# A change to a kernel

A Trainium2 kernel in Tile. Each change is traced through the code before it is run; then its result is given, and at the end why.

## The reference

~~~python
import numpy as np
import jax
import jax.numpy as jnp
def _softmax(x, axis=-1):
    return jax.nn.softmax(x, axis=axis)
def _gelu(x):
    return jax.nn.gelu(x, approximate=True)
def _silu(x):
    return jax.nn.silu(x)
def _sigmoid(x):
    return jax.nn.sigmoid(x)
def _layernorm(x, axis=-1, eps=1e-05):
    m = jnp.mean(x, axis=axis, keepdims=True)
    v = jnp.var(x, axis=axis, keepdims=True)
    return (x - m) / jnp.sqrt(v + eps)
def _scatter_add(tgt, idx, src, axis=0):
    return tgt.at[idx].add(src)
def _segment_sum(src, seg, n):
    return jax.ops.segment_sum(src, seg, n)
kernel_name = 'mk_pixart_seq_d1_seqx_r4_8f379d'
def setup_inputs(seed: int=0):
    np.random.seed(seed)
    _w = jnp.asarray
    def _rec_inputs():
        import jax
        import jax.numpy as jnp
        _rk = jax.random.key(seed)
        x = -0.0003929 + 0.9999 * jax.random.normal(jax.random.fold_in(_rk, 1), (8, 512, 256), jnp.float32)
        _lenS = 512 - jax.random.randint(jax.random.fold_in(_rk, 7), (8,), 0, max(1, 512 // 4) + 1, jnp.int32)
        _lenS2 = 64 - jax.random.randint(jax.random.fold_in(_rk, 8), (8,), 0, max(1, 64 // 4) + 1, jnp.int32)
        cond_1024 = 0.00782532 + 1.00527 * jax.random.normal(jax.random.fold_in(_rk, 11), (8, 256), jnp.float32)
        _ctx_1024P = jax.random.normal(jax.random.fold_in(_rk, 12), (8, 16, 256), jnp.float32)
        _ctx_1024c = jax.random.dirichlet(jax.random.fold_in(_rk, 512), 0.3 * jnp.ones((16,), jnp.float32), (8, 64))
        _ctx_1024t = jnp.einsum('bsk,bkd->bsd', _ctx_1024c, _ctx_1024P)
        _ctx_1024t = _ctx_1024t * jax.lax.rsqrt(jnp.mean(jnp.square(_ctx_1024t)) + 1e-12) * 0.953939
        ctx_1024 = -0.000761806 + 0.999296 * (_ctx_1024t + 0.3 * jax.random.normal(jax.random.fold_in(_rk, 612), (8, 64, 256), jnp.float32))
        return (x, cond_1024, ctx_1024)
    x, cond_1024, ctx_1024 = _rec_inputs()
    def _L0_xcond_setup():
        import jax, jax.numpy as jnp
        import numpy as np
        H = 256
        RH = 2 * H
        E = 3
        B, T, P = (8, 512, 64)
        LN_EPS = 1e-05
        def _layer_norm(x, gamma, beta):
            mu = jnp.mean(x, axis=-1, keepdims=True)
            var = jnp.mean(jnp.square(x - mu), axis=-1, keepdims=True)
            return (x - mu) * jax.lax.rsqrt(var + LN_EPS) * gamma + beta
        key = jax.random.key(seed)
        ks = jax.random.split(key, 24)
        s = lambda fan_in: 1.0 / np.sqrt(fan_in)
        inp = {'mix_hidden_states': jax.random.normal(ks[0], (B, T, H), jnp.float32), 'global_anchor': jax.random.normal(ks[1], (B, H), jnp.float32), 'prototype_bank': jax.random.normal(ks[2], (B, P, H), jnp.float32), 'ln_gamma': jnp.ones((H,), jnp.float32), 'ln_beta': jnp.zeros((H,), jnp.float32), 'Wq': jax.random.normal(ks[3], (H, H), jnp.float32) * s(H), 'Wk': jax.random.normal(ks[4], (H, H), jnp.float32) * s(H), 'Wv': jax.random.normal(ks[5], (H, H), jnp.float32) * s(H), 'router_W': jax.random.normal(ks[6], (3 * H, E), jnp.float32) * s(3 * H), 'router_b': jnp.zeros((E,), jnp.float32), 'e_w1': jax.random.normal(ks[7], (E, 3 * H, RH), jnp.float32) * s(3 * H), 'e_b1': jnp.zeros((E, RH), jnp.float32), 'e_w2': jax.random.normal(ks[8], (E, RH, H), jnp.float32) * s(RH), 'e_b2': jnp.zeros((E, H), jnp.float32), 'gate_w1': jax.random.normal(ks[9], (3 * H, H), jnp.float32) * s(3 * H), 'gate_b1': jnp.zeros((H,), jnp.float32), 'gate_w2': jax.random.normal(ks[10], (H, H), jnp.float32) * s(H), 'gate_b2': jnp.zeros((H,), jnp.float32), 'out_w': jax.random.normal(ks[11], (H, H), jnp.float32) * s(H), 'out_b': jnp.zeros((H,), jnp.float32)}
        return inp
    _L0_xcond_all = _L0_xcond_setup()
    _L0_xcond_in = {k: v for k, v in _L0_xcond_all.items() if k in ('ln_gamma', 'ln_beta', 'Wq', 'Wk', 'Wv', 'router_W', 'router_b', 'e_w1', 'e_b1', 'e_w2', 'e_b2', 'gate_w1', 'gate_b1', 'gate_w2', 'gate_b2', 'out_w', 'out_b')}
    del _L0_xcond_all
    return {'x': x, 'cond_1024': cond_1024, 'ctx_1024': ctx_1024, 'L0_xcond_ln_gamma': _L0_xcond_in['ln_gamma'], 'L0_xcond_ln_beta': _L0_xcond_in['ln_beta'], 'L0_xcond_Wq': _L0_xcond_in['Wq'], 'L0_xcond_Wk': _L0_xcond_in['Wk'], 'L0_xcond_Wv': _L0_xcond_in['Wv'], 'L0_xcond_router_W': _L0_xcond_in['router_W'], 'L0_xcond_router_b': _L0_xcond_in['router_b'], 'L0_xcond_e_w1': _L0_xcond_in['e_w1'], 'L0_xcond_e_b1': _L0_xcond_in['e_b1'], 'L0_xcond_e_w2': _L0_xcond_in['e_w2'], 'L0_xcond_e_b2': _L0_xcond_in['e_b2'], 'L0_xcond_gate_w1': _L0_xcond_in['gate_w1'], 'L0_xcond_gate_b1': _L0_xcond_in['gate_b1'], 'L0_xcond_gate_w2': _L0_xcond_in['gate_w2'], 'L0_xcond_gate_b2': _L0_xcond_in['gate_b2'], 'L0_xcond_out_w': _L0_xcond_in['out_w'], 'L0_xcond_out_b': _L0_xcond_in['out_b']}
def reference(x, cond_1024, ctx_1024, L0_xcond_ln_gamma, L0_xcond_ln_beta, L0_xcond_Wq, L0_xcond_Wk, L0_xcond_Wv, L0_xcond_router_W, L0_xcond_router_b, L0_xcond_e_w1, L0_xcond_e_b1, L0_xcond_e_w2, L0_xcond_e_b2, L0_xcond_gate_w1, L0_xcond_gate_b1, L0_xcond_gate_w2, L0_xcond_gate_b2, L0_xcond_out_w, L0_xcond_out_b):
    import jax
    import jax.numpy as jnp
    def _L0_xcond_ref(mix_hidden_states, global_anchor, prototype_bank, ln_gamma, ln_beta, Wq, Wk, Wv, router_W, router_b, e_w1, e_b1, e_w2, e_b2, gate_w1, gate_b1, gate_w2, gate_b2, out_w, out_b):
        import jax, jax.numpy as jnp
        import numpy as np
        H = 256
        RH = 2 * H
        E = 3
        B, T, P = (8, 512, 64)
        LN_EPS = 1e-05
        def _layer_norm(x, gamma, beta):
            mu = jnp.mean(x, axis=-1, keepdims=True)
            var = jnp.mean(jnp.square(x - mu), axis=-1, keepdims=True)
            return (x - mu) * jax.lax.rsqrt(var + LN_EPS) * gamma + beta
        x = mix_hidden_states
        nx = _layer_norm(x, ln_gamma, ln_beta)
        q = nx @ Wq
        k = prototype_bank @ Wk
        v = prototype_bank @ Wv
        scores = jnp.einsum('bth,bph->btp', q, k) * H ** (-0.5)
        weights = jax.nn.softmax(scores, axis=-1)
        evidence = jnp.einsum('btp,bph->bth', weights, v)
        anchor = jnp.broadcast_to(global_anchor[:, None, :], nx.shape)
        combined = jnp.concatenate([nx, evidence, anchor], axis=-1)
        router_logits = combined @ router_W + router_b
        router_probs = jax.nn.softmax(router_logits, axis=-1)
        h = jax.nn.silu(jnp.einsum('btc,ecr->bter', combined, e_w1) + e_b1)
        expert_out = jnp.einsum('bter,erh->bteh', h, e_w2) + e_b2
        routed = jnp.sum(expert_out * router_probs[..., None], axis=-2)
        g = jax.nn.sigmoid(jax.nn.silu(combined @ gate_w1 + gate_b1) @ gate_w2 + gate_b2)
        refined_delta = g * (routed @ out_w + out_b)
        return x + refined_delta
    x = _L0_xcond_ref(x, cond_1024, ctx_1024, L0_xcond_ln_gamma, L0_xcond_ln_beta, L0_xcond_Wq, L0_xcond_Wk, L0_xcond_Wv, L0_xcond_router_W, L0_xcond_router_b, L0_xcond_e_w1, L0_xcond_e_b1, L0_xcond_e_w2, L0_xcond_e_b2, L0_xcond_gate_w1, L0_xcond_gate_b1, L0_xcond_gate_w2, L0_xcond_gate_b2, L0_xcond_out_w, L0_xcond_out_b)
    return x
_drawn_inputs = setup_inputs
def setup_inputs(seed=0):
    import zlib
    import numpy as np
    out = dict(_drawn_inputs(seed))
    spreads = {'L0_xcond_ln_gamma': (1.0, 0.2),
     'L0_xcond_ln_beta': (0.0, 0.622),
     'L0_xcond_router_b': (0.0, 0.8),
     'L0_xcond_e_b1': (0.0, 0.41),
     'L0_xcond_e_b2': (0.0, 0.1),
     'L0_xcond_gate_b1': (0.0, 0.8),
     'L0_xcond_gate_b2': (0.0, 0.8),
     'L0_xcond_out_b': (0.0, 0.1)}
    factors = {}
    for name, (base, spread) in spreads.items():
        noise = np.random.default_rng([zlib.crc32(name.encode()), seed]).standard_normal(out[name].shape)
        drawn = base * np.exp(spread * noise) if base else spread * noise
        out[name] = jnp.asarray(drawn.astype(out[name].dtype))
    for name, factor in factors.items():
        out[name] = (out[name] * factor).astype(out[name].dtype)
    return out
~~~

## The kernel

This version passes the check below. Parts that the changes do not touch are left out, as marked.

~~~python
from contextlib import ExitStack
import concourse.bass as bass
import concourse.tile as tile
from concourse import mybir
from concourse.masks import make_identity
from concourse._compat import with_exitstack
F32 = mybir.dt.float32
AF = mybir.ActivationFunctionType
ALU = mybir.AluOpType
AX = mybir.AxisListType
PSUM = bass.MemoryType.PSUM
@with_exitstack
# ... lines 13 to 36 left out
):
    nc = tc.nc
    P = 128
    B, T, H = x.shape
    CT = context.shape[1]
    E, C3, RH = e_w1.shape
    KH = H // P
    NT = T // P
    RC = RH // P
# ... lines 46 to 49 left out
    ED = E - 1
    NP = B // 2
    LN_EPS = 1e-5
    SCALE = float(H) ** -0.5
    const = ctx.enter_context(tc.tile_pool(name="const", bufs=1))
    dram = ctx.enter_context(tc.tile_pool(name="dram", bufs=2, space=bass.MemoryType.DRAM))
    setup = ctx.enter_context(tc.tile_pool(name="setup", bufs=2))
    xpool = ctx.enter_context(tc.tile_pool(name="xpool", bufs=2))
    npool = ctx.enter_context(tc.tile_pool(name="npool", bufs=2))
    work = ctx.enter_context(tc.tile_pool(name="work", bufs=2))
    hpool = ctx.enter_context(tc.tile_pool(name="hpool", bufs=1))
# ... lines 61 to 63 left out
    def bank(i, name):
        ps = psum.tile([P, 512], F32, tag=f"b{i}", name=name)
        bank_of[ps.name] = i
        return ps
    def spares(*banks):
        spare[:] = banks
    def misc(name):
# ... lines 71 to 78 stand in the diff
    behind_t = const.tile([P, 1], F32, tag="behind_t", name="behind_t")
    def gpsimd_behind(column):
        nc.gpsimd.tensor_copy(behind_t, column)
# ... lines 82 to 84 left out
    TB = 32
    NH = T // 2
    NJ = NH // TB
    SIDES = [(i, h) for i in range(2) for h in range(2)]
# ... lines 89 to 92 left out
        lo = h * NH + a * P
# ... lines 94 to 102 left out
    def load_x_blocks(b):
        S["xb", b] = xpool.tile([P, KH, T], F32, tag="xb", name=f"xb_{b}")
        load_blocks([S["xb", b][:, k, :] for k in range(KH)], x[b], 5 if b == B - 2 else 0)
    def rows_of(w):
# ... lines 107 to 126 stand in the diff
    rw, rw2, m0, rw_all, gamma_all = (
        scr[:, NL : NL + 3 * KH * E].rearrange("p (k e) -> p k e", e=E),
        scr[:, NL + P : NL + P + KH * TB].rearrange("p (k e) -> p k e", e=TB),
        scr[:, NL + 2 * P : NL + 2 * P + KH * B],
        scr[:, NL + 4 * P : NL + 4 * P + H * E].rearrange("p (d e) -> p d e", e=E),
# ... lines 132 to 141 left out
    for src, n in (
        (e_b1.rearrange("e (c p) -> (e c) p", p=P), NE),
        (gate_b1.rearrange("(c p) -> c p", p=P), KH),
        (ln_gamma.rearrange("(c p) -> c p", p=P), KH),
        (ln_beta.rearrange("(c p) -> c p", p=P), KH),
        (gate_b2.rearrange("(c p) -> c p", p=P), KH),
# ... lines 148 to 168 left out
    S1, S2, S4 = range(3)
    def load_first(g, part):
        src, n = (e_w1[g], RH) if g < E else (gate_w1, H)
        lo = part * KH
# ... lines 173 to 178 left out
        src = e_w1[g] if g < E else gate_w1
        nc.sync.dma_start(wa[g], rows_of(src[anchor, :]))
    def combine(a, sums, add):
        (a11, a12), (a21, a22) = a
        s1, s2, s4 = sums
# ... lines 184 to 209 left out
    QB = 32
# ... lines 211 to 229 left out
        for _ in range(n):
# ... lines 231 to 272 left out
        ps = bank(1, "ps_kq").rearrange("p (m n) -> p m n", n=H)
# ... lines 274 to 282 left out
        ps = bank(1 - m, f"ps_m_{m}")
# ... lines 284 to 290 left out
        first = m0[:, m * B : (m + 1) * B]
# ... lines 292 to 299 left out
        ps = bank(1, "ps_rb")
# ... lines 301 to 309 left out
        dst = rrow.rearrange("e (i j) -> e j i", i=2)
        src = ps[:ED, :B].rearrange("e (j i) -> e j i", i=2)
        nc.scalar.activation(dst, src, AF.Identity, bias=rb_c[:, 0:1])
# ... lines 313 to 323 left out
    def spread_router_bias():
        for i in range(2):
            nc.gpsimd.dma_start(
                rbias[row_half(i), :, :].rearrange("p j e -> p (j e)"),
                rbd[i].rearrange("j e -> (j e)").partition_broadcast(CT),
            )
# ... lines 330 to 343 stand in the diff
    abias = const.tile([P, NCH, B], F32, tag="abias", name="abias")
    ar = {}
    def turned(ps, rows_of_k, weights, first):
# ... lines 347 to 355 left out
        ps = bank(3, "ps_ar_e")[:, : KH * QB]
# ... lines 357 to 360 left out
        ps = bank(7, "ps_ar")
# ... lines 362 to 364 left out
        blocks = work.tile([P, KH, T], F32, tag="xg", name="ar_blocks", bufs=1)[:, 0, :]
# ... lines 366 to 370 left out
    def anchor_columns(g):
        n = RC if g < E else KH
        cs = slice(g * RC, g * RC + n)
        nc.vector.tensor_tensor(
            abias[:, cs, :],
            ar[g].rearrange("p (c b) -> p c b", b=QB)[:, :, :B],
            b1_c[:, cs].unsqueeze(2).to_broadcast([P, n, B]),
            ALU.add,
# ... lines 379 to 384 stand in the diff
    ow_sb = const.tile([P, KH, H], F32, tag="ow_sb", name="ow_sb")
    gw2_sb = const.tile([P, KH, H], F32, tag="gw2_sb", name="gw2_sb")
    gw2s = const.tile([P, 3, P], F32, tag="gw2s", name="gw2s")
    w2 = {}
    def load_blocks(dst, src, halved=0):
        for k, plane in enumerate(dst):
            for i in range(P // TB):
                lo = k * P + i * TB
                n = NH if k * (P // TB) + i < halved else T
                for t in range(0, T, n):
                    nc.sync.dma_start(
                        plane[i * TB : (i + 1) * TB, t : t + n].rearrange("r (j c) -> r j c", c=TB),
# ... lines 397 to 412 stand in the diff
        if u == 0:
            w2["T"] = [
                work.tile([P, T], F32, tag="r22", name="w2T_0", bufs=1),
                work.tile([P, 2, NJ, TB], F32, tag="w", name="w2T_1", bufs=1).rearrange(
# ... lines 417 to 423 left out
    def second_layer(u):
        e, i = u // 2, 2 * (u % 2)
        ps = bank((4, 6, 7, 3)[u % 4], f"ps_w2o_{u}")
        for d in range(2):
            for k in range(KH):
                c = k * H + d * P
                nc.tensor.matmul(
                    ps[:, d * H : (d + 1) * H], w2["T"][u % 2][:, c : c + P], ow_sb[:, k, :],
                    start=(k == 0), stop=(k == KH - 1),
                )
        c = e * RC + i
# ... lines 435 to 440 stand in the diff
            [[a[:, :, k, i, :] for k in range(2)] for i in range(2)],
            [w2s[:, s, e * RC // 2 : (e + 1) * RC // 2, :] for s in (S1, S2, S4)],
# ... lines 443 to 451 left out
    S = {}
# ... lines 453 to 502 left out
        sums = lg[:, 2, a * NT : (a + 1) * NT]
# ... lines 504 to 524 left out
        xg = work.tile([P, KH, T], F32, tag="xg", name=f"xg_{b}", bufs=1)
# ... lines 526 to 528 left out
        xg = S.pop(("xg", b))
# ... lines 530 to 534 left out
    def combine_x(j, engine, ts=range(4)):
        b11, b21, b12, b22 = (S["nxT", 2 * j + i][:, k, :] for i in range(2) for k in range(KH))
        if 0 in ts:
            S["T", j] = work.tile([P, 3, T], F32, tag="T", name=f"T_{j}", bufs=1)
        t1, t2, t4 = (S["T", j][:, i, :] for i in range(3))
        t3 = b12
        for i, (dst, p, q) in enumerate(((t1, b12, b11), (t2, b22, t1), (t3, b22, b12), (t4, b21, t2))):
# ... lines 542 to 544 left out
        ps = misc(f"ps_s_{j}")
# ... lines 546 to 557 left out
        ps = S.pop(("ps_s", j))
# ... lines 559 to 636 left out
    def spread_probabilities(j):
        n = E * NJ
        prT = work.tile([P, TB], F32, tag="prT", name=f"prT_{j}", bufs=1)
        nc.vector.transpose(prT, pr)
        pd = dram.tile([len(SIDES), E * NH], F32, tag="pd", name=f"pd_{j}")
        for q, (i, h) in enumerate(SIDES):
# ... lines 643 to 654 stand in the diff
        if ("vw", j) not in S and j > JS:
            S["vw", j] = w1[:, KH, :]
        elif ("vw", j) not in S:
            S["vw", j] = work.tile([P, R0 + ED], F32, tag="vw", name=f"vw_{j}", bufs=1)
        n0, n1 = (g * RH, (g + 1) * RH) if g < E else (G0, R0 + ED)
        vw = S["vw", j][:, n0:n1]
        ps = misc(f"ps_vw_{j}_{g}")[:, : n1 - n0]
# ... lines 662 to 676 left out
    JS = NP - 2
# ... lines 678 to 711 left out
        ((b11, b12), (b21, b22)), ts = block_columns(part)
        t1, t2, t4 = (t.rearrange("p k b c -> p k (b c)") if len(t.shape) > 3 else t for t in ts)
        dst, p, m = ((t1, b12, b11), (t2, b22, t1), (b12, b22, b12), (t4, b21, t2))[n]
# ... lines 715 to 717 left out
    def late_product(part, n, ps, start=False):
        ((b11, b12), (b21, b22)), ts = block_columns(part)
        t1, t2, t4 = (t.rearrange("p k b c -> p k (b c)") if len(t.shape) > 3 else t for t in ts)
# ... lines 721 to 724 left out
        first, second = S["vw", JS], w1[:, KH, :]
# ... lines 726 to 755 left out
    U, Z, Y = {}, {}, {}
    last_half, finished = {}, {}
    def product(ps, lhsT, rhs, start=False):
        return nc.tensor.matmul(ps, lhsT, rhs, start=start, stop=True, skip_group_check=not start)
# ... lines 760 to 783 left out
    def silu(j, n, i, d, src=None):
        c = 2 * GROUPS[n] + d
        h = chunk(n, i, d)
        nc.scalar.activation(
            h, h if src is None else src, AF.Silu, bias=abias[:, c, 2 * j + i : 2 * j + i + 1]
        )
    def add(n, i, d, part):
        h = chunk(n, i, d)
# ... lines 792 to 797 stand in the diff
        return nx_operands(j, n, which)[1:]
    def nx_operands(j, n, which):
        q = GROUPS[n]
        c = 2 * q
        A, Bx, T_ = S["nxT", 2 * j], S["nxT", 2 * j + 1], S["T", j]
        def a(k, d):
            return w1[:, k, (c + d) * P : (c + d + 1) * P]
        dst, lhsT, rhs = {
            1: (U, a(0, 0), A[:, 0, :]),
            2: (Y, a(1, 0), A[:, 1, :]),
            3: (Z, ws[:, S4, q, :], Bx[:, 1, :]),
            4: (U, a(1, 1), T_[:, 2, :]),
            5: (Z, ws[:, S1, q, :], T_[:, 0, :]),
# ... lines 811 to 816 left out
    def weigh_chunk(j, m, i, d):
        q = GROUPS[m]
        if d is None:
            b12 = hidden(j, q, 0, 1)
# ... lines 821 to 827 stand in the diff
            for step in steps.get(point, ()):
                step()
        for i in range(2):
            for k in range(KH):
                S["hg", i, k] = hpool.tile([P, T], F32, tag=f"hg{i}{k}", name=f"hg_{2 * j + i}_{k}")
# ... lines 833 to 849 left out
    SLOTS = (
# ... lines 851 to 905 left out
        "P3.6 P4.6 | df.5 s01.5 w00.6",
        "P3.4 P4.4 | s01.6 a10.6",
    )
    LATE = (
        "s01.4 a10.4",
        "s10.6 s10.4",
        "w01.5 w01.6 w01.4 w10.6 w10.4 df.6 df.4",
    )
    HOME = {
        "U.0": 0, "Z.0": 2, "Y.0": 3, "W.0": 1, "Y.2": 4, "Z.2": 5, "U.1": 6, "Z.1": 7,
        "U.2": 1, "Y.3": 3, "Y.1": 2, "U.3": 0, "Z.3": 4, "U.4": 5, "Y.4": 2, "U.6": 3,
        "Z.6": 6, "U.5": 1, "Z.5": 4, "Z.4": 7, "Y.5": 2, "Y.6": 0,
    }
    ORDER_3 = (
# ... lines 920 to 945 left out
        "P4.6t/0 P4.4b/1 df.6 P4.6t/1 P4.3b/0 U.6/0 w11.6 P4.3b/1 U.6/1 V.4/0 df.3 P4.5t/1 "
        "s01.3 V.4/1 P4.4t/0 w11.4 P4.6b/0 s01.5 P4.4t/1 P4.6b/1 w01.3 "
    )
    LATE_3 = (
        "",
        "s10.4 s01.4 s01.6",
        "w01.5 w10.4 w01.4 w01.6 df.4",
    )
    HOME_3 = {
        "Z.1": 7, "U.1": 4, "Z.3": 5, "I2.0": 6, "I3.0": 1, "U.2": 7, "W.0": 3, "Z.2": 6,
        "I2.2": 1, "I3.1": 3, "Z.5": 0, "Y.1": 2, "U.5": 5, "Y.2": 6, "Z.4": 0, "X.1": 2,
        "X.2": 6, "I2.1": 1, "U.3": 2, "I3.2": 6, "U.4": 3, "Y.3": 0, "Y.5": 4, "Z.6": 1,
        "U.6": 6, "X.5": 7, "Y.4": 4, "Y.6": 0, "X.3": 7, "X.4": 1, "X.6": 0,
    }
    SLOTS_0 = (
# ... lines 961 to 1013 left out
        "U.5 P3.5 | w11.5",
        "P4.5 P4.6 | lg1.0 lg1.1",
        "P3.5 P4.4 | s01.6 lg1.2 lg1.3",
        "P3.6 P4.5 | s01.4 a10.5",
    )
    UNITS_0 = (
        "s10.5 w01.6 a10.6 s01.5 s10.6",
        "w01.4",
        "t2 w10.5",
        "t3 xb0 xb1 w01.5",
        "t4",
        "t5 w10.6",
    )
    LATE_0 = ("", "", "df.1 df.2 df.3 df.4 df.5 df.6")
    HOME_0 = {
        "U.0": 0, "Z.0": 2, "Y.0": 3, "W.0": 1, "U.2": 4, "Z.1": 5, "U.1": 6, "Y.1": 7, "Z.2": 1,
        "Y.2": 2, "U.6": 3, "U.3": 7, "Y.3": 0, "U.5": 2, "Z.3": 5, "U.4": 1, "Z.4": 0, "Y.4": 6,
        "Y.6": 4, "Z.6": 5, "Y.5": 6, "Z.5": 0,
    }
    def half_layers(j):
        slots, late, home = (SLOTS, LATE, HOME) if j else (SLOTS_0, LATE_0, HOME_0)
# ... lines 1035 to 1061 left out
        b0 = 2 * j + 2
# ... lines 1063 to 1092 left out
        def step(token):
# ... lines 1094 to 1127 left out
            elif kind == "s01":
                silu(j, n, 0, 1, U[n])
                read_bank(U[n])
# ... lines 1131 to 1139 stand in the diff
                half(token, k)
            for token in steps.split():
                step(token)
# ... lines 1143 to 1148 left out
    TOP, BOTTOM = row_half(0), row_half(1)
    LOW, HIGH = slice(0, NH), slice(NH, T)
    def inner_tiles():
        first, second = (xpool.tile([P, NT, H], F32, tag="x", name=f"inner_{i}") for i in range(2))
        first, second = (t.rearrange("p t h -> p (t h)") for t in (first, second))
# ... lines 1154 to 1168 left out
        add = nc.vector.tensor_tensor
        for p, step in steps:
# ... lines 1171 to 1195 left out
        x2, x3 = (S["nxT", 2 * j + i][:, 1, :] if ("nxT", 2 * j + i) in S else None for i in range(2))
        c1, c2, c3 = S["in"]
        sub = lambda dst, p, q: nc.vector.tensor_tensor(dst, p, q, ALU.subtract)
        todo = {
            "x1": lambda: nc.scalar.copy(c2[TOP, LOW], x2[BOTTOM, HIGH]),
            "x2": lambda: nc.scalar.copy(c1[BOTTOM, LOW], c1[TOP, HIGH]),
            "x3": lambda: nc.scalar.copy(c1[BOTTOM, HIGH], c2[TOP, HIGH]),
            "x4": lambda: nc.scalar.copy(c3[TOP], x3[BOTTOM, HIGH]),
            "d1": lambda: sub(c1[TOP, LOW], x2[TOP, HIGH], x2[TOP, LOW]),
# ... lines 1205 to 1212 left out
        for step in steps:
# ... lines 1214 to 1218 left out
        def a(v):
            q = 2 * m + v
            return w1[:, 1, 2 * q * P : (2 * q + 1) * P] if p == 2 else ws[:, S4, q, :]
# ... lines 1222 to 1231 left out
    def last_half_layers(j):
# ... lines 1233 to 1245 left out
        banks = {"U.0": U[0], "Z.0": Z[0], "Y.0": Y[0]}
# ... lines 1247 to 1250 left out
        def read(key):
            read_bank(banks[key])
            return banks[key]
# ... lines 1254 to 1288 left out
        def quarters(p, m):
            return S["h", p - 2, m].rearrange("p r (a t) -> p (r a) t", t=NH)
        def step(token):
# ... lines 1292 to 1327 left out
            elif kind[0] == "a":
                role = {"a00": "Y", "a11": "U", "a10": "Z"}[kind]
                add(n, int(kind[1]), int(kind[2]), read(f"{role}.{n}"))
            else:
# ... lines 1332 to 1340 stand in the diff
    gate_sums = {}
    def gate_differences(j, steps=range(4)):
        (b11, b12), (b21, b22) = [[S["hg", i, k] for i in range(2)] for k in range(2)]
        if 0 in steps:
            gate_sums[j] = [
                work.tile([P, T], F32, tag=tag, name=f"g_{name}_{j}", bufs=n)
                for name, tag, n in (("t2", "r21", 1), ("t3", "yb", 2), ("t4", "yb", 2))
            ]
        t2, t3, t4 = gate_sums[j]
        todo = ((b12, b12, b11), (t2, b22, b12), (t3, t2, b11), (t4, b21, t2))
        for n in steps:
            dst, p, m = todo[n]
# ... lines 1353 to 1358 stand in the diff
        hg = [[S["hg", i, k] for i in range(2)] for k in range(2)]
        (b11, b12), (b21, b22) = hg
        gw = [[gw2_sb[:, k, i * P : (i + 1) * P] for k in range(2)] for i in range(2)]
        def scratch_x(tag):
            return work.tile([P, T], F32, tag=tag, name=f"g_{tag}_{j}", bufs=1)
        def gate(k, i, src, part=None):
            if part is not None:
                nc.vector.tensor_tensor(hg[k][i], src, part, ALU.add)
                src = hg[k][i]
            nc.scalar.activation(hg[k][i], src, AF.Sigmoid, bias=gb2_c[:, k : k + 1])
        t2, t3, t4 = gate_sums.pop(j)
        g1, g2, g22 = scratch_x("r11"), scratch_x("r12"), scratch_x("r22")
        u, z, y = (bank(i, f"ps_g{n}_{j}") for n, i in (("u", 0), ("z", 2), ("y", 4)))
        product(u, gw[0][0], b11, start=True)
        product(z, gw2s[:, S1, :], b12, start=True)
        finish, finish_silu, weigh_last = S.pop(("late", j))
        finish()
        nc.scalar.copy(g1, u)
        nc.scalar.copy(g22, z)
        run("first")
        spares(6, 7, 4)
        product(y, gw[0][1], b21, start=True)
        product(u, gw2s[:, S2, :], t2)
# ... lines 1382 to 1388 left out
        run("values")
        product(u, gw[1][0], t3)
        gate(1, 1, g22, u)
        run("begin")
# ... lines 1393 to 1399 stand in the diff
            for q in range(NQ):
# ... lines 1401 to 1406 stand in the diff
                d, p, m = (
                    S["h", ii, e].rearrange("p (q k) t -> p q k t", k=2)[:, :, kk, :]
                    for kk, ii in ((k, i), (k2, i2), (k3, i3))
                )
                nc.vector.tensor_tensor(d, p, m, ALU.subtract)
# ... lines 1412 to 1425 stand in the diff
            rows_out = out[2 * j + row, ts, :].rearrange("(j r) c -> r j c", r=TB)
            for m in range(P // TB):
                lo = i * P + m * TB
                queues[m % len(queues)].dma_start(
                    rows_out[:, :, lo : lo + TB],
# ... lines 1431 to 1442 stand in the diff
            nc.vector.transpose(yb, xb)
            nc.vector.tensor_tensor(r, r, S["hg", row, i], ALU.mult)
            nc.vector.tensor_tensor(r, r, yb, ALU.add)
        def gated(ps, i, row, ts):
            g = S["hg", row, i][:, ts]
            nc.vector.tensor_tensor(g, ps, g, ALU.mult)
            return g
        def finish_late(r, ps, i, row):
            g = gated(ps, i, row, slice(0, T))
# ... lines 1452 to 1457 stand in the diff
        ug = u
        u, y, z = (bank(i, f"ps_{n}2_{j}") for i, n in ((1, "u"), (3, "y"), (5, "z")))
# ... lines 1460 to 1490 stand in the diff
            rest = work.tile([P, 2, NT, P], F32, tag="xg", name="rest", bufs=1)
            for n, part in enumerate((S["hg", 0, 0], r)):
                pt = misc(f"pt_rest_{n}")
                for t in range(NT):
                    ts = slice(t * P, (t + 1) * P)
# ... lines 1496 to 1512 left out
        rest = turn_rest(r11)
# ... lines 1514 to 1518 left out
        y = work.tile([P, NT, P], F32, tag="yb", name="y_rows")
        for t in range(NT):
            finish_rows(y[:, t, :], rest, tokens[t], t, nc.sync if t % 2 else nc.scalar)
    with tc.manual_schedule(engines=None):
# ... lines 1523 to 1528 left out
        for dst, src in late_rows:
# ... lines 1530 to 1606 left out
        late = []
        for j in range(NP):
            within, between = {}, {}
            def put(where, n, step, *args):
                where.setdefault(n, []).append(lambda: step(*args))
# ... lines 1612 to 1631 left out
            elif j == JS:
                first, second, third, fourth = late_values(1, (6, 5, 7))
                put(within, 1, first)
                put(within, 5, second)
                put(within, 6, lambda third=third: third()())
                put(within, 7, fourth)
# ... lines 1638 to 1645 stand in the diff
                    put(between, "third", inner_weights, ((3, 3), (3, 4)))
                    put(between, "P1", inner_x, j + 1, ("x1",))
                put(between, "begin", transpose_blocks, b0)
# ... lines 1649 to 1659 stand in the diff
                if j + 1 == JS:
                    put(between, "P6", lambda: late.append(late[2]()))
# ... lines 1662 to 1670 stand in the diff
                    def late_start():
                        late[:] = late_values(0, (0, 2, 4))
                    put(between, "P1", late_start)
                    put(between, "P5", lambda: late[0]())
                put(between, "P7", softmax, j + 1)
                if j + 1 < JS:
# ... lines 1677 to 1686 stand in the diff
_INS = ["x", "cond_1024", "ctx_1024"] + [
    "L0_xcond_" + n
# ... lines 1689 to 1714 left out
~~~

## The check

Each version is built for the chip and then run in the instruction-level simulator with its race detector on. The run must end, and the outputs must be finite and agree with the reference within bounds. A version can fail by a data race, a semaphore race, a deadlock, NaN or inf, wrong values, a read of memory that it has not written, or a refusal by the build. The simulator fills memory that was never written with NaN and refuses most reads of bytes that still belong to an earlier tile. Tile gives a tile its slot at its first write; tiles of one tag take their slots in the order in which the code first writes them, while other ready work may be reordered; a deadlock over slots is found when the kernel is built.

## Change 1, to the kernel above

~~~diff
--- before.py
+++ after.py
@@ -71,8 +71,8 @@
         spare.append(spare.pop(0))
         return bank(spare[-1], name)
     spares(4, 6, 7, 5)
-    def h_tile(i, g, name):
-        return hpool.tile([P, RC, T], F32, tag=f"h{i}{g}", name=name)
+    def h_tile(i, name):
+        return hpool.tile([P, E, RC, T], F32, tag=f"h{i}", name=name)
     ident = const.tile([P, P], F32, tag="ident", name="ident")
     eps_t = const.tile([P, 1], F32, tag="eps_t", name="eps_t")
     warm_t = const.tile([P, 1], F32, tag="warm_t", name="warm_t")
@@ -107,20 +107,21 @@
         return w.rearrange("(k p) n -> p k n", p=P)
     NX = B * CT // P
     HK = KH * RH
-    def scratch(i, g, name):
-        return h_tile(i, g, name).rearrange("p r t -> p (r t)")
+    scr_tiles = [h_tile(i, f"scr_{i}") for i in range(2)]
+    def scratch(i, g):
+        return scr_tiles[i][:, g].rearrange("p r t -> p (r t)")
     def by_k(flat, n):
         return flat.rearrange("p (k n) -> p k n", n=n)
-    scr = scratch(1, 2, "scr_ctx")
+    scr = scratch(1, 2)
     ctx_sb, ctxT = by_k(scr[:, :HK], H), by_k(scr[:, HK:], B * CT)
-    scr = scratch(1, 1, "scr_w")
+    scr = scratch(1, 1)
     wk_sb, wq_sb, wqT, wv_sb = (by_k(scr[:, i * KH * H : (i + 1) * KH * H], H) for i in range(4))
-    scr = scratch(0, 2, "scr_k")
+    scr = scratch(0, 2)
     wkT, wkqT = (by_k(scr[:, i * KH * H : (i + 1) * KH * H], H) for i in range(2))
     rrow = scr[:ED, HK : HK + B]
-    scr = scratch(0, 0, "scr_wa0")
+    scr = scratch(0, 0)
     wa = {0: by_k(scr[:, :HK], RH), E: by_k(scr[:, HK : HK + KH * H], H)}
-    scr = scratch(1, 0, "scr_small")
+    scr = scratch(1, 0)
     rows = scr[:, P : 2 * P]
     zeros = nc.const_aps.tensor(0.0, [P, P])
     NL = 2 * P + H
@@ -330,14 +331,14 @@
     def store_router_rows(j):
         S["vrd", j] = dram.tile([2, ED, CT], F32, tag="vrd", name=f"vrd_{j}")
         for i in range(2):
-            nc.gpsimd.dma_start(
+            (nc.sync if j else nc.gpsimd).dma_start(
                 S["vrd", j][i].rearrange("e c -> c e"), S["vw", j][row_half(i), R0:]
             )
     def spread_router_rows(j):
         vrd = S.pop(("vrd", j))
         S["vr", j] = work.tile([P, ED, 2, TB], F32, tag="vr", name=f"vr_{j}", bufs=1)
         for i in range(2):
-            nc.gpsimd.dma_start(
+            (nc.sync if j else nc.gpsimd).dma_start(
                 S["vr", j][row_half(i), :, :, :].rearrange("p e g c -> p (e g c)"),
                 vrd[i].rearrange("e c -> (e c)").partition_broadcast(CT),
             )
@@ -379,6 +380,8 @@
         )
     w2o = const.tile([P, NE, H], F32, tag="w2o", name="w2o")
     w2s = const.tile([P, 3, NE // 2, P], F32, tag="w2s", name="w2s")
+    HC = P // 2
+    wsub = const.tile([P, 2, 3, E, HC], F32, tag="wsub", name="wsub")
     b2o = const.tile([P, KH, E], F32, tag="b2o", name="b2o")
     b2T = const.tile([P, KH, QB], F32, tag="b2T", name="b2T")
     nc.gpsimd.memset(b2T, 0.0)
@@ -397,16 +400,15 @@
                         src[t : t + n, lo : lo + TB].rearrange("(j r) c -> r j c", r=TB),
                     )
     def late_scratch():
-        scr = scratch(1, 1, "scr_wa")
+        scr = scratch(1, 1)
         wa[1], wa[2] = by_k(scr[:, :HK], RH), by_k(scr[:, HK:], RH)
     def load_second(e):
         if e + 1 < E:
             block = xpool.tile([P, KH, RH], F32, tag="xb", name=f"w2_{e}")
             w2[e] = [block[:, k, :] for k in range(KH)]
         else:
-            w2[e] = [
-                work.tile([P, RH], F32, tag=tag, name=f"w2_{e}_{tag}", bufs=1) for tag in ("r11", "r12")
-            ]
+            block = wsub.rearrange("p a s e c -> p (a s e c)")
+            w2[e] = [block[:, k * RH : (k + 1) * RH] for k in range(KH)]
         load_blocks(w2[e], e_w2[e])
     def transpose_second(u):
         e, i = u // 2, 2 * (u % 2)
@@ -435,6 +437,68 @@
         nc.scalar.copy(w2o[:, c : c + 2, :].rearrange("p c n -> p (c n)"), ps)
         if i:
             combine_second(e)
+        if u == 2 * E - 1:
+            for p in SPLIT:
+                combine_sub(p)
+    SPLIT = (2, 4)
+    def combine_sub(p):
+        (a11, a12), (a21, a22) = sub_weights(p)
+        s1, s2, s4 = sub_sums(p)
+        add = nc.gpsimd.tensor_tensor
+        add(s1, a21, a22, ALU.add)
+        add(s2, s1, a11, ALU.subtract)
+        add(a21, a21, a11, ALU.subtract)
+        add(s4, s2, a12, ALU.subtract)
+        for a in (s2, a11):
+            nc.gpsimd.tensor_scalar_mul(a, a, -1.0)
+    def restore_sub(p):
+        (a11, _), (a21, _) = sub_weights(p)
+        nc.gpsimd.tensor_scalar_mul(a11, a11, -1.0)
+        nc.gpsimd.tensor_tensor(a21, a21, a11, ALU.add)
+    def sub_weights(p):
+        lo = P if p == 4 else 0
+        w = w2o[:, 1::2, lo : lo + P].rearrange("p (e v) c -> p v e c", v=2)
+        return [[w[:, v, :, i * HC : (i + 1) * HC] for v in range(2)] for i in sub_rows(p)]
+    def sub_rows(p):
+        return (1, 0) if p == 4 else (0, 1)
+    def sub_sums(p):
+        return [wsub[:, SPLIT.index(p), s] for s in (S1, S2, S4)]
+    def sub_blocks(j, p):
+        i, k = (1, 0) if p == 4 else (0, 1)
+        return [
+            [S["h", i][:, :, 2 * v + k, t * NH : (t + 1) * NH] for t in range(2)] for v in range(2)
+        ]
+    def sub_temps(j):
+        def pieces(flat):
+            return [by_e(flat[:, n * E * NH : (n + 1) * E * NH]) for n in range(2)]
+        if j == JS:
+            tail = pieces(S["vw", j])
+        else:
+            tail = [
+                by_e(xpool.tile([P, NT, H], F32, tag="x", name=f"sub_{j}_{n}").rearrange("p t h -> p (t h)")[:, : E * NH])
+                for n in range(2)
+            ]
+        held = work.tile([P, 2 * ED * T], F32, tag="pb", name=f"sub_{j}", bufs=1)
+        S["sub", j] = {2: pieces(held), 4: tail}
+    def by_e(flat):
+        return flat.rearrange("p (e t) -> p e t", t=NH)
+    def sub_step(j, p, n):
+        (b11, b12), (b21, b22) = sub_blocks(j, p)
+        t1, t2 = S["sub", j][p]
+        dst, src = {0: (t1, b12), 1: (t1, b11), 5: (t2, b22), 2: (t2, t1), 3: (b12, b22), 4: (b21, t2)}[n]
+        if n in (0, 5):
+            nc.sync.dma_start(dst, src)
+        else:
+            nc.gpsimd.dma_start(dst, src, accum_op=ALU.add)
+    def sub_operands(j, p, n):
+        (a11, a12), (a21, a22) = sub_weights(p)
+        s1, s2, s4 = sub_sums(p)
+        (b11, b12), (b21, b22) = sub_blocks(j, p)
+        t1, t2 = S["sub", j][p]
+        return {
+            1: (a11, b11), 2: (a12, b21), 3: (s4, b22), 4: (a22, b21),
+            5: (s1, t1), 6: (s2, t2), 7: (a21, b12),
+        }[n]
     def combine_second(e):
         a = w2o[:, e * RC : (e + 1) * RC, :].rearrange("p (q k) (i c) -> p q k i c", k=2, i=2)
         combine(
@@ -643,12 +707,19 @@
             nc.gpsimd.dma_start(
                 pd[q].rearrange("(n c) -> n c", c=TB), prT[q * TB : q * TB + n, :]
             )
-        S["pb", j] = work.tile([P, 2, 2, E, NH], F32, tag="pb", name=f"pb_{j}", bufs=1)
+        first = [work.tile([P, T], F32, tag=f"r1{i + 1}", name=f"pb0_{j}_{i}", bufs=1) for i in range(2)]
+        rest = work.tile([P, 2, 2, ED, NH], F32, tag="pb", name=f"pb_{j}", bufs=1)
+        for i in range(2):
+            nc.gpsimd.dma_start(by_side(first[i]), pd[2 * i : 2 * i + 2, :NH].partition_broadcast(P))
         for i in range(2):
             nc.gpsimd.dma_start(
-                S["pb", j][:, i].rearrange("p h e t -> p h (e t)"),
-                pd[2 * i : 2 * i + 2].partition_broadcast(P),
-            )
+                rest[:, i].rearrange("p h e t -> p h (e t)"),
+                pd[2 * i : 2 * i + 2, NH:].partition_broadcast(P),
+            )
+        S["pb", j] = first, rest
+    def probabilities(j, i, e):
+        first, rest = S["pb", j]
+        return rest[:, i, :, e - 1, :] if e else by_side(first[i])
     def by_side(flat):
         return flat.rearrange("p (h t) -> p h t", h=2)
     def value_weights(j, g, copy=nc.scalar.copy, whole=True):
@@ -792,6 +863,11 @@
         nc.vector.tensor_tensor(h, h, part, ALU.add)
     def keep_part(n, i, d, part):
         nc.scalar.copy(chunk(n, i, d), part)
+    def hidden_tiles(j):
+        for i in range(2):
+            S["h", i] = h_tile(i, f"h_{2 * j + i}")
+            for e in range(E):
+                S["h", i, e] = S["h", i][:, e]
     def hidden(j, q, k, i):
         return S["h", i, 2 * q // RC][:, (2 * q + k) % RC, :]
     def nx_factors(j, n, which):
@@ -821,7 +897,15 @@
             nc.vector.tensor_tensor(b12, b12, hidden(j, q, 0, 0), ALU.subtract)
         else:
             h = by_side(hidden(j, q, d, i))
-            nc.vector.tensor_tensor(h, h, S["pb", j][:, i, :, 2 * q // RC, :], ALU.mult)
+            p = probabilities(j, i, 2 * q // RC)
+            if j == NP - 1 or not d or i:
+                nc.vector.tensor_tensor(h, h, p, ALU.mult)
+                return
+            for t in range(2):
+                if t == q % 2:
+                    nc.vector.scalar_tensor_tensor(h[:, t, :], h[:, t, :], -1.0, p[:, t, :], ALU.mult, ALU.mult)
+                else:
+                    nc.vector.tensor_tensor(h[:, t, :], h[:, t, :], p[:, t, :], ALU.mult)
     def gate_layer(j, steps):
         n = 0
         def run(point):
@@ -1131,9 +1215,7 @@
             else:
                 silu(j, n, i, d)
         opened = set()
-        for e in range(E):
-            for i in range(2):
-                S["h", i, e] = h_tile(i, e, f"h_{2 * j + i}_{e}")
+        hidden_tiles(j)
         for slot in slots:
             products, steps = slot.split("|")
             for k, token in enumerate(products.split()):
@@ -1332,9 +1414,7 @@
                 i, d = int(kind[1]), int(kind[2])
                 src = {"s01": "U"}.get(kind) if not n else {"s00": "Y", "s10": "X", "s01": "U"}.get(kind)
                 silu(j, n, i, d, None if src is None else read(f"{src}.{n}"))
-        for e in range(E):
-            for i in range(2):
-                S["h", i, e] = h_tile(i, e, f"h_{2 * j + i}_{e}")
+        hidden_tiles(j)
         for token in ORDER_3.split():
             step(token)
         S["late", j] = [lambda t=tokens: [step(x) for x in t.split()] for tokens in LATE_3]
@@ -1353,6 +1433,9 @@
             nc.vector.tensor_tensor(dst, p, m, ALU.subtract)
     def outputs(j, steps):
         last = j == NP - 1
+        if last:
+            for p in SPLIT:
+                restore_sub(p)
         def run(point):
             for step in steps.get(point, ()):
                 step()
@@ -1393,7 +1476,6 @@
         weigh_last()
         run("gate")
         NQ = NE // 2
-        pb = S["pb", j]
         def a(q, i, k):
             return w2o[:, 2 * q + k, i * P : (i + 1) * P]
         def experts(ps, lhs, k, i, start=False):
@@ -1401,6 +1483,16 @@
                 product(ps, lhs(q), hidden(j, q, k, i), start=start and q == 0)
         def combo(s):
             return lambda q: w2s[:, s, q, :]
+        def fourth_differences():
+            def quarters(k, i, e, at):
+                return S["h", i, e].rearrange("p c (h t) -> p (c h) t", h=2)[:, at, :]
+            for e in range(E):
+                for lo, step, op in ((1, 3, ALU.subtract), (0, 5, ALU.add)):
+                    d, b21 = (
+                        quarters(k, i, e, slice(lo + 2 * k, lo + 2 * k + step + 1, step))
+                        for k, i in ((0, 1), (1, 0))
+                    )
+                    nc.vector.tensor_tensor(d, b21, d, op)
         def subtract(dst, other):
             (k, i), (k2, i2), (k3, i3) = dst, *other
             for e in range(E):
@@ -1412,14 +1504,15 @@
         def bias_sum(role, i, row):
             r = work.tile([P, T], F32, tag=role, name=f"{role}_{j}", bufs=1)
             nc.scalar.activation(
-                by_side(r), pb[:, row, :, 1, :], AF.Identity, bias=b2o[:, i, 0:1],
+                by_side(r), probabilities(j, row, 1), AF.Identity, bias=b2o[:, i, 0:1],
                 scale=b2o[:, i, 1:2],
             )
+            return r
+        def bias_rest(r, i, row):
             for e in range(2, E):
                 nc.vector.scalar_tensor_tensor(
-                    by_side(r), pb[:, row, :, e, :], b2o[:, i, e : e + 1], by_side(r), ALU.mult, ALU.add
+                    by_side(r), probabilities(j, row, e), b2o[:, i, e : e + 1], by_side(r), ALU.mult, ALU.add
                 )
-            return r
         def keep(r, ps):
             nc.vector.tensor_tensor(r, r, ps, ALU.add)
         def store(yb, i, row, ts, queues):
@@ -1431,12 +1524,16 @@
                     yb[m * TB : (m + 1) * TB, ts].rearrange("r (j c) -> r j c", c=TB),
                 )
         def finish(r, ps, i, row):
+            nc.vector.tensor_tensor(r, r, ps, ALU.add)
+            finish_sum(r, i, row)()
+        def finish_sum(r, i, row):
             yb = work.tile([P, T], F32, tag="yb", name=f"yb_{2 * j + row}_{i}")
-            nc.vector.tensor_tensor(r, r, ps, ALU.add)
             nc.vector.tensor_tensor(r, r, S["hg", row, i], ALU.mult)
             nc.vector.transpose(yb, r)
-            nc.gpsimd.tensor_tensor(yb, yb, S["xb", 2 * j + row][:, i, :], ALU.add)
-            store(yb, i, row, slice(0, T), (nc.sync,))
+            def send():
+                nc.gpsimd.dma_start(yb, S["xb", 2 * j + row][:, i, :], accum_op=ALU.add)
+                store(yb, i, row, slice(0, T), (nc.sync,))
+            return send
         def finish_early(r, i, row):
             xb = S["xb", 2 * j + row][:, i, :]
             yb = work.tile([P, T], F32, tag="yb", name=f"yb_{2 * j + row}_{i}")
@@ -1452,6 +1549,52 @@
             nc.vector.tensor_tensor(r, r, g, ALU.add)
             nc.vector.transpose(g, r)
             store(g, i, row, slice(0, T), (nc.scalar, nc.sync))
+        def split_products(sums, send):
+            chain, fifth, banks = (
+                {p: bank(b, f"ps_{name}{p}_{j}") for p, b in zip(SPLIT, bs)}
+                for name, bs in (("chain", (0, 2)), ("fifth", (6, 7)), ("split", (5, 4)))
+            )
+            tile_ = work.tile([P, KH, T], F32, tag="xg", name=f"sub_g_{j}", bufs=1)
+            rest = {p: tile_[:, n, :] for n, p in enumerate(SPLIT)}
+            near, far = ({p: (TOP, BOTTOM)[sub_rows(p)[n]] for p in SPLIT} for n in range(2))
+            def home(p, n):
+                if n in (1, 6, 7):
+                    return chain[p][far[p], LOW]
+                if n == 5:
+                    return fifth[p][near[p], LOW]
+                return banks[p][far[p] if n == 4 else near[p], HIGH if n == 3 else LOW]
+            def both(n):
+                todo = [(home(p, n), *sub_operands(j, p, n)) for p in SPLIT]
+                for e in range(E):
+                    for ps, lhs, rhs in todo:
+                        product(ps, lhs[:, e, :], rhs[:, e, :], start=n in (1, 2, 4, 5) and e == 0)
+            def read(n, dst, rows, ts):
+                for p in SPLIT:
+                    src, to = home(p, n), dst[p][rows[p], ts]
+                    if ts == slice(0, T):
+                        src, to = src.unsqueeze(1).to_broadcast([HC, 2, NH]), by_side(to)
+                    nc.scalar.copy(to, src)
+            both(1)
+            read(1, rest, near, LOW)
+            both(2)
+            for p in (4, 2):
+                sub_step(j, p, 4)
+            run("split")
+            send()
+            both(6)
+            read(6, banks, near, HIGH)
+            both(5)
+            read(5, banks, far, HIGH)
+            read(5, rest, near, HIGH)
+            both(7)
+            read(7, rest, far, slice(0, T))
+            both(3)
+            for p in SPLIT:
+                nc.vector.tensor_tensor(sums[p], sums[p], rest[p], ALU.add)
+            run("last")
+            both(4)
+            for p in SPLIT:
+                keep(sums[p], banks[p])
         r11, r22, r12, r21 = (
             bias_sum(f"r{i + 1}{row + 1}", i, row) for i, row in ((0, 0), (1, 1), (0, 1), (1, 0))
         )
@@ -1460,31 +1603,50 @@
         experts(u, lambda q: a(q, 0, 0), 0, 0, start=True)
         product(ug, gw[1][1], t4)
         gate(1, 0, ug)
+        bias_rest(r11, 0, 0)
         keep(r11, u)
         run("P1")
         experts(z, combo(S1), 0, 1, start=True)
         subtract((0, 1), ((1, 1), (0, 1)))
+        bias_rest(r22, 1, 1)
         keep(r22, z)
+        bias_rest(r12, 0, 1)
+        bias_rest(r21, 1, 0)
+        if not last:
+            sub_temps(j)
+            for n in (0, 5, 1, 2):
+                sub_step(j, 2, n)
         run("P8")
         subtract((0, 0), ((0, 1), (0, 0)))
         run("P5")
         experts(u, combo(S2), 0, 1)
         keep(r12, u)
-        gpsimd_behind(r12[:, 0:1])
+        if not last:
+            fourth_differences()
+            for n in (0, 5, 1):
+                sub_step(j, 4, n)
+            run("t1")
+            sub_step(j, 4, 2)
+            for p in SPLIT:
+                sub_step(j, p, 3)
+            run("t2")
+        else:
+            gpsimd_behind(r12[:, 0:1])
         run("P6")
-        if j + 1 < NP:
-            experts(y, lambda q: a(q, 0, 1), 1, 0, start=True)
-            finish(r11, y, 0, 0)
-            run("P2")
-            subtract((0, 1), ((1, 0), (0, 1)))
-            experts(u, lambda q: a(q, 1, 0), 0, 0)
-            finish(r22, u, 1, 1)
-            run("P7")
+        if not last:
             experts(z, combo(S4), 1, 1)
             finish(r12, z, 0, 1)
             run("P3")
-            experts(u, lambda q: a(q, 1, 1), 0, 1)
-            finish(r21, u, 1, 0)
+            experts(u, lambda q: a(q, 1, 0), 0, 0)
+            keep(r21, u)
+            keep(r22, u)
+            send = finish_sum(r22, 1, 1)
+            run("P7")
+            split_products({2: r11, 4: r21}, send)
+            sends = [finish_sum(r11, 0, 0), finish_sum(r21, 1, 0)]
+            run("turn")
+            for send in sends:
+                send()
             run("P4")
             return
         def turn_rest(r):
@@ -1638,8 +1800,8 @@
             if j + 1 < NP:
                 b0, b1 = 2 * j + 2, 2 * j + 3
                 if j + 2 < NP:
-                    put(between, "begin", load_x, b0 + 2)
-                    put(between, "begin", load_x, b1 + 2)
+                    put(between, "split", load_x, b0 + 2)
+                    put(between, "last", load_x, b1 + 2)
                 else:
                     put(between, "first", inner_weights, ((3, 1), (2, 1), (2, 2), (2, 4)))
                     put(between, "second", inner_weights, ((3, 2), (2, 3)))
@@ -1649,11 +1811,11 @@
                 put(between, "gate", regroup_x, b1)
                 put(between, "values", value_weights, j + 1, E)
                 put(between, "begin", store_router_rows, j + 1)
-                put(between, "begin", spread_router_rows, j + 1)
+                put(between, "P1", spread_router_rows, j + 1)
                 put(between, "P8", transpose_blocks, b1)
                 if j == JS:
                     put(between, "P8", inner_x, j + 1, ("x4",))
-                    put(between, "P5", inner_x, j + 1, ("d1", "d2", "d3", "d4", "x2", "x3"))
+                    put(between, "P6", inner_x, j + 1, ("d1", "d2", "d3", "d4", "x2", "x3"))
                 if j + 1 == JS:
                     put(between, "P6", lambda: late[1]())
                 put(between, "P6", scores, j + 1)
@@ -1662,9 +1824,13 @@
                 put(between, "P6", exponents, j + 1)
                 if j + 1 == JS:
                     put(between, "P6", lambda: late.pop()())
+                    put(between, "P3", lambda: late[3]())
                     for n in range(4):
-                        put(between, "P6", late_difference, 1, n)
-                put(between, "P6", combine_x, j + 1, nc.gpsimd)
+                        put(between, "P3", late_difference, 1, n)
+                put(between, "t1", combine_x, j + 1, nc.gpsimd, (0,))
+                put(between, "t2", combine_x, j + 1, nc.gpsimd, (1,))
+                put(between, "P3", combine_x, j + 1, nc.gpsimd, (2,))
+                put(between, "split", combine_x, j + 1, nc.gpsimd, (3,))
                 if j + 1 < JS:
                     put(between, "P6", value_weights, j + 1, 2)
                 elif j + 1 == JS:
@@ -1677,10 +1843,8 @@
                     put(between, "P7", value_weights, j + 1, 0)
                 put(between, "P7", evidence_logits, j + 1)
                 put(between, "P7", router_logits, j + 1)
-                if j + 1 == JS:
-                    put(between, "P7", lambda: late[3]())
-                put(between, "P3", turn_weights, j + 1)
-                put(between, "P3", router_exp, j + 1)
+                put(between, "turn", turn_weights, j + 1)
+                put(between, "turn", router_exp, j + 1)
             gate_layer(j, within)
             (half_layers if j + 1 < NP else last_half_layers)(j)
             outputs(j, between)
~~~

### Trace

1. The hunks in order.
- `h_tile`: six tags `h{i}{g}` of [P, RC, T] become two tags `h0`, `h1` of [P, E, RC, T]; `hpool` has bufs=1.
- Set-up scratch becomes slices of two `scr_tiles`, also in `late_scratch`.
- The `vrd` and `vr` DMAs move to `nc.sync` for j > 0.
- New const `wsub` [P, 2, 3, 3, 64]; `w2[2]` lands in it instead of tags `r11`, `r12`.
- New `combine_sub`, `restore_sub`: GpSimd edits `w2o` in place and fills `wsub`.
- New `sub_temps` (tags `x`, `pb`, `vw`), `sub_step` (DMA copies and accumulates), `sub_operands`.
- `pb` splits into `first` (tags `r11`, `r12`) and `rest` (tag `pb`).
- `hidden_tiles`; a sign flip in `weigh_chunk`; `fourth_differences`; `bias_rest`.
- `finish` adds x by an accumulating DMA.
- `split_products`: banks 0, 2, 6, 7, 5, 4 and tag `xg`.
- Schedule points move.

2. Sizes: P=128, T=512, H=256, KH=2, RC=4, E=3, NE=12, NQ=6, NH=256, NP=4, JS=2, HC=64. `hpool` keeps 6×8 KiB = 2×24 KiB. `wsub` adds 4608 bytes. Tag `pb` falls from 12288 to 8192 bytes, both as `rest` and as `held`. The net growth is 512 bytes per partition.

3. Do merged tags block slots? `h_0` now takes slot `h0` only after every reader of `scr_0`, and `h_1` only after every reader of `wa[1]`, `wa[2]` and `ctxT`. Those readers are called in left-out lines, so the printed lines show no cycle.

4. `wsub` flat holds 1152 columns; `w2[2]` uses 0:512 and 512:1024. `combine_sub` runs at u=5, after `w2["T"][u % 2]` was consumed, hence after the transposes of `w2[2]` were traced. It also follows `combine_second(e)`, so `w2s` sums the unedited `w2o`. It edits only odd chunks `w2o[:, 1::2]`. For j<3 the remaining whole-chunk users are `a(q,0,0)` and `a(q,1,0)`, chunk 2q, even. `restore_sub` gives a11 = −(−A11) and a21 = (A21−A11)+A11 before the last pair reads the odd chunks.

5. Inner product p=2 (lower case is the stored value). Temps: t1=b12+b11, t2=b22+t1, b12←b12+b22, b21←b21+t2. With b11 stored as −B11: t1=B12−B11, t2=B22+B12−B11. Products: P1=(−A11)(−B11), P5=S1·t1, P6=(−S2)·t2, P7=(A21−A11)(B12+B22), P3=(S2−A12)·b22, P4=A22·b21. Winograd's T2=B22−B12+B11 equals −t2 and T3=B22−B12 equals −(b12+b22) only if B22 is also stored negated. Then t2=−T2, P6=S2·T2, P7=(−S3)(−T3), P3=(−S4)(−B22), and P4=A22(B21−T2)=−A22·T4. So blocks (v=0,t=0) and (v=1,t=1) need the minus sign.

6. Does `weigh_chunk` supply it? It flips for i=0, d=1, half `t == q % 2`, j<3. With q=2e+v the chunk is `(2q+1)%4` = 2v+1, which is `2 * v + k` for k=1, and q%2=v. The diagonal blocks are negated. `hidden(j,q,1,0)` has one other printed reader, `fourth_differences`.

7. `fourth_differences` must form b21−t2 with the same signs. Index = 2c+h. lo=1, step=3: d at 1, 4 (c0 h1, c2 h0); b21 at 3, 6 (c1 h1, c3 h0); these are off-diagonal, unflipped, and subtract gives b21−t2. lo=0, step=5: d at 0, 5; b21 at 2, 7 (c1 h0, c3 h1); these are flipped, and add gives −b21+t2. The diagonal blocks of p=4 come out negated, as step 5 requires. The write to h(0,1) is traced after `experts(u, combo(S2), 0, 1)` reads it.

8. Assembly in `split_products`, p=2 (near TOP, far BOTTOM). The chain at bank 0 [BOTTOM, LOW] holds P1, then U2=P1+P6, then U3=U2+P7.
- C11 = bank 5 [TOP, LOW] P2 + rest[TOP, LOW] P1.
- C12 = bank 5 [TOP, HIGH] U2+P3 + rest[TOP, HIGH] P5.
- C21 = bank 5 [BOTTOM, LOW] −A22·T4 + rest[BOTTOM, LOW] U3.
- C22 = bank 5 [BOTTOM, HIGH] P5 + rest[BOTTOM, HIGH] U3.
All four match. For p=4, `sub_rows` swaps the halves in weights and partitions alike. All four quarters of `rest` are written before the add.

9. PSUM written-bits. The Trainium skill, "PSUM — Partial Sum Buffer", states that a start matmul clears the bits of the bank on the quadrants it writes, that engine writes leave the bits alone, and that a later matmul without start overwrites where the bit is clear. Bank 5, p=2: `both(2)` has `start=n in (1, 2, 4, 5) and e == 0` true at e=0 and writes `banks[p][near, LOW]`. That clears bits of columns 0:512 on partitions 0–63 and sets them on 0:256 only. `read(6, banks, near, HIGH)` writes U2 into columns 256:512 with `nc.scalar.copy`; the bits stay clear. `both(3)` targets `banks[p][near, HIGH]`, and n=3 is outside the start set. Does anything set those bits in between? `both(6)`, `both(7)` write the chain and `both(5)` writes `fifth`; no matmul touches that region. So the e=0 matmul of P3 overwrites U2, and e=1, 2 add to it. C12 becomes P3+P5 and loses U2=P1+P6, a full-size term. Bank 4 does the same on partitions 64–127. A quarter of the `r11` and `r21` split terms is wrong for j=0, 1, 2, on every schedule, and finite.

10. The far half differs: `both(4)` starts on [far, LOW], clearing bits but keeping the copied P5 in [far, HIGH], which no matmul touches. The chain's `both(6)`, `both(7)` find the bits set by `both(1)` on the same columns and add.

11. Outer sums. u=P1+P6 goes to r12; z=P5+P3 finishes r12 (z restarted nowhere, bank 5 reused only afterwards); u+P7 goes to r21 and r22. `sub_step(j, p, 4)` changes b21 after `both(2)` reads it and before `both(4)`. `sub_step(j, p, 3)` follows steps 0 and 5 in trace order.

12. Tag reuse. `bias_sum` tiles `r11_j`, `r12_j` follow `first`; `bias_sum` reads only e=1, in `rest`. `held` takes tag `pb` after the four `bias_rest` reads, moved ahead of `sub_temps`. It needs 2×768 of 2048 columns; the `x` tiles give 768 of 1024; `vw` has R0+ED columns, with R0 defined in left-out lines. `load_x` moves to "split" and "last"; its slots wait on `both(5)`, `both(6)` reading the tails, which do not depend on those loads in printed lines.

13. Legality. The Trainium skill, "DMA: Bandwidth & Descriptors", ties accumulation to GpSimd-issued DMAs; `sub_step` and `send` issue those on `nc.gpsimd`, SBUF to SBUF. Each accumulate reads bytes an earlier DMA wrote within a tracked tile, and Tile places the waits. GpSimd ops touch only `w2o`, `wsub`. Matmul outputs start at partition 0 or 64 with 256 columns, fp32. ScalarE PSUM writes are 4-byte, and its copies read one bank and write another.

14. Weighing. The overwrite in step 9 is certain once the kernel runs, and yields finite wrong outputs. A slot deadlock (steps 3, 12) would come earlier, but it depends on left-out lines. The forecast is wrong values.

Verdict before the run: it gives wrong values (chance of passing: 7 in 100).

### Result

The version gave wrong values.

~~~text
output 0 (8, 512, 256): relative error 1.227e-01 (under 2e-2 is asked for); farthest at (0, 485, 241): 3.1404342651367188 for -0.028407394886016846
~~~

## Trying a fix

Step 9 found this fault. The message's farthest point, (0, 485, 241), lies in `r21`, the p=4 sum: column 241 is partition 113, in `near` = `BOTTOM`, and token 485 lies in `HIGH`, the quarter step 9 names. The other number, 1.227e-01, covers the whole output.

~~~diff
--- before.py
+++ after.py
@@ -1561,7 +1561,7 @@
                 if n in (1, 6, 7):
                     return chain[p][far[p], LOW]
-                if n == 5:
+                if n in (3, 5):
                     return fifth[p][near[p], LOW]
-                return banks[p][far[p] if n == 4 else near[p], HIGH if n == 3 else LOW]
+                return banks[p][far[p] if n == 4 else near[p], LOW]
             def both(n):
                 todo = [(home(p, n), *sub_operands(j, p, n)) for p in SPLIT]
@@ -1586,8 +1586,8 @@
             both(5)
             read(5, banks, far, HIGH)
-            read(5, rest, near, HIGH)
             both(7)
             read(7, rest, far, slice(0, T))
             both(3)
+            read(5, rest, near, HIGH)
             for p in SPLIT:
                 nc.vector.tensor_tensor(sums[p], sums[p], rest[p], ALU.add)
~~~

P3 now accumulates onto P5 in `fifth`, where `both(5)` set the same bits, after P5 alone has been copied to `banks` far. The later copy puts P5+P3 into `rest`, and U2 stays in `banks` near, where no matmul lands afterwards. No tile or bank is added, and every quarter of `rest` is still written before the sum. The remaining risk is a second wrong term or sign in left-out lines; passing is likely. Chance of passing: 88 in 100.

The patched version passed the check.

The run confirms that the outputs agree once P3 adds to P5 in `fifth` and the copied P1+P6 is left alone; it was not made on a chip. The patch cures the fault and keeps the split products. The near copy out of `fifth` now waits for `both(3)`, since it carries P3 too. Its hunks were tested only together. The printed code shows no second place where a matmul without start lands on a region seeded by an engine write.

## Why change 1 failed

The rule is from the Trainium skill, "PSUM — Partial Sum Buffer": a matmul without start adds only where the written-bit is set; a start matmul clears the bits of its whole bank on the quadrants it writes and sets only those of its own output columns, and a ScalarE write sets none. Before the change, the sums `u`, `y` and `z` were built in PSUM by matmuls alone, on the same columns. The page gives the overwrite as measured on trn2, with no error raised, so a chip would produce wrong numbers too; this kernel on a chip is not run.

The trace in hindsight. Step 9 decided it, with the real cause.

The first run ended with finite values, which settles the doubt of step 14: no slot deadlock from steps 3 and 12. Step 3 rested on left-out readers of the scratch tiles, step 4 on the left-out transposes, and step 12 on the unprinted `R0`. The partition ranges in step 9 took `row_half` as 0–63 and 64–127, which the farthest element supports. Step 12 passed over `g1` and `g2`, which take the tags `r11` and `r12` between `first` and the `bias_sum` tiles. In step 13 the sentence "Each accumulate reads bytes an earlier DMA wrote" is too wide: `sub_step(j, p, 3)` adds `b22` to `b12`, and VectorE wrote both. The outcome does not turn on it. The trace named no second fault, and the patched version passed, so none was hidden behind the first under this check.

To carry over. When a change seeds a PSUM region with a ScalarE or VectorE write and then issues a matmul without start onto it, find the last start matmul on that bank and quadrant, and check that it, or a matmul after it, has written those same columns. If none has, the seed is overwritten, which is harmless only for a seed of zeros.
